# A change to a kernel

A Trainium2 kernel in raw Bass. Each change is traced through the code before it is run; then its result is given, and at the end why.

## The inputs

The reference program's inputs, by name, type and shape:

~~~text
x: float32 [6250, 256]
src: int32 [100000]
dst: int32 [100000]
edge_attr_64: float32 [100000, 64]
L0_gnn_Wq: float32 [256, 256]
L0_gnn_bq: float32 [256]
L0_gnn_Wk: float32 [256, 256]
L0_gnn_bk: float32 [256]
L0_gnn_Wv: float32 [256, 256]
L0_gnn_bv: float32 [256]
L0_gnn_We: float32 [256, 64]
L0_gnn_Wskip: float32 [256, 256]
L0_gnn_bskip: float32 [256]
L0_mix_Wq: float32 [256, 256]
L0_mix_bq: float32 [256]
L0_mix_Wk: float32 [256, 256]
L0_mix_bk: float32 [256]
L0_mix_Wv: float32 [256, 256]
L0_mix_bv: float32 [256]
L0_mix_Wo: float32 [256, 256]
L0_mix_bo: float32 [256]
L0_mix_W1: float32 [256, 1024]
L0_mix_b1: float32 [1024]
L0_mix_W2: float32 [1024, 256]
L0_mix_b2: float32 [256]
L0_mix_ln1_g: float32 [256]
L0_mix_ln1_b: float32 [256]
L0_mix_ln2_g: float32 [256]
L0_mix_ln2_b: float32 [256]
L0_ffn_Wr: float32 [256, 8]
L0_ffn_br: float32 [8]
L0_ffn_W1: float32 [8, 256, 256]
L0_ffn_b1: float32 [8, 256]
L0_ffn_g1: float32 [8, 256]
L0_ffn_be1: float32 [8, 256]
L0_ffn_m1: float32 [8, 256]
L0_ffn_v1: float32 [8, 256]
L0_ffn_W2: float32 [8, 256, 256]
L0_ffn_b2: float32 [8, 256]
L0_ffn_g2: float32 [8, 256]
L0_ffn_be2: float32 [8, 256]
L0_ffn_m2: float32 [8, 256]
L0_ffn_v2: float32 [8, 256]
L0_ffn_Wo: float32 [8, 256, 256]
L0_ffn_bo: float32 [8, 256]
~~~

## The kernel

This version passes the check below. Parts that the changes do not touch are left out, as marked.

~~~python
from contextlib import ExitStack
import numpy as np
import concourse.bass as bass
from concourse import mybir
F32 = mybir.dt.float32
I32 = mybir.dt.int32
F32R = mybir.dt.float32r
ALU = mybir.AluOpType
ACT = mybir.ActivationFunctionType
AX = mybir.AxisListType.X
N, E_, D, ED = 6250, 100000, 256, 64
H, C = 8, 32
T = 125
NT, ET = N // T, E_ // T
BN = 2 * T
NB = N // BN
FF = 1024
NX = 8
LN_EPS, BN_EPS, Z_EPS, S_EPS = 1e-5, 1e-3, 1e-6, 1e-16
EP, E2 = ET // 2, 2 * T
SB = 18
STEPS = NB * SB
SU = 6
SI = STEPS // SU
assert STEPS >= EP + NT - 1 and SB % SU == 0
RK, R, RA = 9, 6, 3
CH = 16
CE = E_ // CH
CT = ET // CH
RW = H + 2
PV = D + H
LAGD = 3
LAGQ = 4
LAGP = 2
LAG = 2
KV = 128 + H // 2
LAGS = 4
WALK = STEPS + LAGQ + SU
BIG = 1.0e30
SCALE = float(C) ** -0.5
R_GNN, R_MKV, R_BO, R_B2, R_G1, R_E1, R_G2, R_E2, R_BR = 0, 1024, 1536, 1792, 2048, 2304, 2560, 2816, 3072
ROWS = 3080
C_BQ, C_B1, C_G1, C_E1, C_FF = 0, 2, 10, 12, 14
COLS = C_FF + 10 * 16
def wait(eng, sem, value):
    if isinstance(value, int) and value <= 0:
        return
    eng.wait_ge(sem, value)
class Order:
    def __init__(self, eng, sem):
        self.eng, self.sem, self.n = eng, sem, 0
    def __call__(self, ins):
        self.n += 1
        ins.then_inc(self.sem, 1)
        self.eng.wait_ge(self.sem, self.n)
    def reset(self):
        self.eng.sem_clear(self.sem)
        self.n = 0
def build(nc, a, out):
    ctx = ExitStack()
    with ctx:
        def sb(name, shape, dt=F32):
            return ctx.enter_context(nc.sbuf_tensor(name, shape, dt))
        def sem(name):
            return ctx.enter_context(nc.semaphore(name))
        def dram(name, shape, dt=F32):
            return nc.dram_tensor(name, shape, dt).ap()
# ... lines 68 to 74 left out
        with early:
            weights = early.enter_context(nc.sbuf_tensor("weights", [128, 12288], F32))
            region_r = early.enter_context(nc.sbuf_tensor("region_r", [128, ET * (RW + 2) + ROWS], F32))
            region_s = early.enter_context(nc.sbuf_tensor("region_s", [128, 11400], F32))
# ... lines 79 to 107 left out
        ksum = sb("ksum", [128, 2])
# ... lines 109 to 193 left out
        fh = carve(None, 2, 2, BN)
        fh1h, fh1l, fh2h, fh2l = (parts_h[:, i] for i in range(4))
        fw = carve(None, 2, 2, NX, parts=T)
        fwt = carve(None, 2, BN, parts=NX)
        fyb = carve(None, 2, 2, D, parts=T)
        psum = ctx.enter_context(nc.psum_tensor("psum", [128, 8, 512], F32))
# ... lines 200 to 233 left out
        f_in = [sem(f"f_in{u}") for u in range(2)]
        f_xn, f_t, f_tc, f_lg, f_sm, f_ex, f_w = sem("f_xn"), sem("f_t"), sem("f_tc"), sem("f_lg"), sem("f_sm"), sem("f_ex"), sem("f_w")
        f_wt, f_wtc, f_h1, f_r1, f_h2, f_r2, f_y, f_ya = (
            sem("f_wt"), sem("f_wtc"), sem("f_h1"), sem("f_r1"), sem("f_h2"), sem("f_r2"), sem("f_y"), sem("f_ya"))
        f_bo, f_bo_done, f_outr = sem("f_bo"), sem("f_bo_done"), sem("f_outr")
        f_wh, f_wl, f_xh, f_r1h, f_r2h = sem("f_wh"), sem("f_wl"), sem("f_xh"), sem("f_r1h"), sem("f_r2h")
        f_stored = [sem(f"f_stored{u}") for u in range(2)]
        CONST_A, CONST_B = 16 * 6, 16 * 9
        block = ctx.enter_context(nc.Block())
        def node_rows(t_expr, k=1):
            return bass.ds(t_expr * T, k * T)
        def tile_pair(ref, place):
            return ref[:, bass.ds(place, 2, CH), :]
        def twice(eng, n, body, order=()):
            body(0, 0)
            body(1, 1)
            for o in order:
                o.reset()
            with eng.Fori(1, n // 2) as it:
                body(it * 2, 0)
                body(it * 2 + 1, 1)
                for o in order:
                    o.reset()
            if n % 2:
                body(n - 1, 0)
                for o in order:
                    o.reset()
        @block.sync
        def _(sp):
# ... lines 263 to 281 left out
            def store_a(t, u):
                sp.wait_ge(xnt_ready, t + 1)
                sp.wait_ge(xnb_ready, t + 1)
                sp.dma_start(xn_d[node_rows(t), :], xnb[:, u, :]).then_inc(a_stored[u], 16)
                sp.dma_start(xnt_d[:, :, node_rows(t)].rearrange("c p n -> p c n"), xnt[:, u]).then_inc(a_stored[u], 16)
                sp.wait_ge(gnn_out, t + 1)
                for i, tab in enumerate((k_tab, v_tab)):
                    sp.dma_start(tab[node_rows(t), :], kv[:, u, i * D:(i + 1) * D]).then_inc(a_stored[u], 16)
                sp.dma_start(skip_d[node_rows(t), :], skp[:, u, :]).then_inc(a_stored[u], 16)
# ... lines 291 to 304 left out
            def load_mix(b, u):
                wait(sp, m_x1, b - 1)
                sp.dma_start(mxt[:, u], xnt_d[:, :, bass.ds(b * BN, BN)].rearrange("c p n -> p c n")).then_inc(m_in[u], 16)
                sp.dma_start(mxn[:, u], xn_d[bass.ds(b * BN, BN), :].rearrange("(t p) d -> p t d", p=T)).then_inc(m_in[u], 16)
            def load_skip(b):
                wait(sp, m_outr, b)
                sp.dma_start(mres[:, :, :], skip_d[bass.ds(b * BN, BN), :].rearrange("(t p) d -> p t d", p=T)).then_inc(m_res_in, 16)
# ... lines 312 to 315 left out
            def load_dst(k, ra, reg):
                i = sp.snap(reg, min_val=0, max_val=EP - 1)
                wait(sp, hott_ready, k - RA + 1)
                sp.dma_start(dstb[:, ra, :], dst_all[bass.ds(i * E2, E2)].partition_broadcast(T)).then_inc(dstb_in[ra], 16)
            def b_body(b, u):
                load_mix(b, u)
                for s in range(SB):
# ... lines 323 to 328 left out
                    sp.dma_start(att_b[:, ra, :], a["attr_p"][:, bass.ds(i * T, T)]).then_inc(att_in[ra], 16)
                    if s >= LAGD or not (isinstance(b, int) and b == 0):
                        load_dst(k - LAGD, ra, late[s % SU])
                    if s == 0 and not (isinstance(b, int) and b < 2):
                        load_skip(b - 2)
                    if s == 11 and not (isinstance(b, int) and b < 2):
                        store_mix(b - 2)
            def store_mix(b):
                sp.wait_ge(m_outr, b + 1)
                sp.dma_start(res_d[bass.ds(b * BN, BN), :].rearrange("(t p) d -> p t d", p=T), mout[:, :, :]).then_inc(m_stored, 16)
            with nc.allow_non_contiguous_dma(reason="one row to every partition"):
                twice(sp, NB, b_body)
                sp.load(late, walk[0:1, 0, STEPS:STEPS + SU])
                for s in range(LAGD):
                    load_dst(STEPS - LAGD + s, s % RA, late[s])
            for b in (NB - 2, NB - 1):
                load_skip(b)
                store_mix(b)
            sp.wait_ge(score_done, STEPS)
            for i, name in enumerate(("w_x1", "w_x2", "w_xo")):
                sp.dma_start(wx[i].rearrange("p e c n -> p (e c) n"),
                             a[name].rearrange("(k p) n -> p k n", p=128)).then_inc(c_ff, 16)
            sp.wait_ge(m_stored, 16 * NB)
            dst_flat = a["dst"].rearrange("(c n) -> c n", c=CH)
            with nc.allow_non_contiguous_dma(reason="replicates dst over the heads"):
# ... lines 354 to 365 left out
            def d_body(it):
                sp.load(regs, walk[0:1, 0, bass.ds(it * SU + LAGD, SU)])
                for s in range(SU):
                    k, ra = it * SU + s, s % RA
                    i = sp.snap(regs[s], min_val=0, max_val=EP - 1)
                    wait(sp, ev_done, k - RA + 1)
                    sp.dma_start(att_d[:, ra, :], a["attr_p"][:, bass.ds(i * T, T)]).then_inc(attv_in[ra], 16)
# ... lines 373 to 375 left out
            sp.wait_ge(acc_done, STEPS)
            def load_res(b, u):
                if not (isinstance(b, int) and b < 2):
                    sp.wait_ge(f_xn, b - 1)
                sp.dma_start(fres[:, u], res_d[bass.ds(b * BN, BN), :].rearrange("(t p) d -> p t d", p=T)).then_inc(f_in[u], 16)
            def store_out(b, u):
                sp.wait_ge(f_outr, b + 1)
                sp.dma_start(out[bass.ds(b * BN, BN), :].rearrange("(t p) d -> p t d", p=T), fyb[:, u]).then_inc(f_stored[u], 16)
            load_res(0, 0)
            load_res(1, 1)
            def e_body(b, u):
                store_out(b, u)
                load_res(b + 2, u)
            e_body(0, 0)
            e_body(1, 1)
            with sp.Fori(1, (NB - 2) // 2) as it:
                e_body(it * 2, 0)
                e_body(it * 2 + 1, 1)
            e_body(NB - 3, 0)
            store_out(NB - 2, 1)
            store_out(NB - 1, 0)
            sp.wait_ge(f_stored[0], 16 * ((NB + 1) // 2))
            sp.wait_ge(f_stored[1], 16 * (NB // 2))
        @block.gpsimd
        def _(pool):
            pool.dma_start(wz[:, :], a["dst_last"].broadcast_to((SI, EP))).then_inc(last_in, 16)
            nc.gpsimd.iota(wi[:, :], [[T, EP]], base=0, channel_multiplier=0).then_inc(walk_steps, 1)
            nc.gpsimd.iota(walk_k[:, 0:SU], [[T, SU]], base=0, channel_multiplier=T * SU).then_inc(walk_steps, 1)
            nc.gpsimd.iota(walk_k[:, SU:2 * SU], [[1, SU]], base=0, channel_multiplier=SU).then_inc(walk_steps, 1)
            nc.gpsimd.iota(node_i[:, :], [[0, 1]], base=0, channel_multiplier=1).then_inc(walk_steps, 1)
            pool.dma_start(src_t[:, :], a["src_t"]).then_inc(c_walk, 16)
            pool.dma_start(dst_t[:, :], a["dst_t"]).then_inc(c_walk, 16)
            pool.wait_ge(skip_row_ready, 1)
            def a_body(t, u):
                pool.wait_ge(xn_ready, t + 1)
                if not (isinstance(t, int) and t < 2):
                    pool.wait_ge(a_stored[u], (t - u) * 40)
                nc.gpsimd.tensor_tensor(xnb[:, u, :], xn[:, u, :], rows[:, R_BO:R_BO + D], ALU.add)
                x_t = x_all[:, bass.ds(t, 1), :].rearrange("p o d -> p (o d)")
                nc.gpsimd.tensor_tensor(x_t, x_t, skip_row, ALU.add).then_inc(xnb_ready, 1)
            twice(pool, NT, a_body)
            for u in range(2):
                pool.wait_ge(a_stored[u], 16 * 5 * (NT // 2))
            def b_body(b):
                for s in range(SB):
                    k, r = b * SB + s, s % RK
                    pool.wait_ge(e_copied, k + 1)
                    pool.sem_inc(gather_go, 1)
                    for w in range(2):
                        nc.gpsimd.indirect_dma_start(
                            kg[r][:, w, :], None, k_tab, bass.IndirectOffsetOnAxis(idx[:, r, w:w + 1], 0), compute_op=ALU.add
                        ).then_inc(gathered[r], 16)
            b_body(0)
            with pool.Fori(1, NB) as b:
                b_body(b)
            def d_body(it):
                for s in range(SU):
                    pool.wait_ge(meta_ready, it * SU + s + 1)
                    pool.sem_inc(gather_go, 1)
                    for w in range(2):
                        nc.gpsimd.indirect_dma_start(
                            vg[:, s, w, :], None, v_tab,
                            bass.IndirectOffsetOnAxis(pv[:, s, w, D + H + 1:D + RW].bitcast(I32), 0), compute_op=ALU.add
                        ).then_inc(v_in[s], 16)
            d_body(0)
            with pool.Fori(1, SI) as it:
                d_body(it)
        @block.tensor
        def _(pe):
# ... lines 445 to 449 left out
            def turn(t, u):
                pe.wait_ge(xn_ready, t + 1)
                wait(pe, xnt_ready, t - 1)
                for c in range(2):
                    last = tr(psum[:, u, c * T:(c + 1) * T], xn[:, u, c * 128:(c + 1) * 128], ident[0:T, 0:T])
                last.then_inc(xn_turned, 1)
            def state(t, u):
                pe.wait_ge(kphi_ready, t + 1)
                for c in range(2):
                    last = mm(psum[:, 6 + c, 0:129], kphi[:, u, c * 128:(c + 1) * 128], vone[:, u, c, :],
                              start=False, stop=False)
                last.then_inc(state_done, 1)
            def a_body(t, u, first=False, last_tile=False):
                pe.wait_ge(xnt_ready, t + 1)
                for half, (read, done) in enumerate(((sq_read, sq_done), (gnn_out, kv_done))):
# ... lines 465 to 468 left out
                    last.then_inc(done, 1)
                if not last_tile:
                    turn(t + 1, 1 - u)
                wait(pe, kphi_ready, t - 1)
                for c in range(2):
                    last = mm(psum[0:T, 4 + u, :], xnt[:, u, c, :], wmkv[:, c, :], start=(c == 0), stop=(c == 1))
                last.then_inc(mkv_done, 1)
                if not first:
                    state(t - 1, 1 - u)
            turn(0, 0)
# ... lines 479 to 491 left out
            def eproj(k, s, turn_of, sets, att, there, done, copied):
                pe.wait_ge(there[s % RA], turn_of * 16)
                wait(pe, copied, k - sets + 1)
                for w in range(2):
                    last = mm(psum[0:T, s % sets * 2 + w, 0:D], att[:, s % RA, :],
                              we[:, w, :], start=True, stop=True)
                last.then_inc(done, 1)
            def qprod(k, s, reg):
                j = pe.snap(reg, min_val=0, max_val=NT - 1)
                pe.wait_ge(hott_ready, k + 1)
                wait(pe, mult_done, k - 1)
                for w in range(2):
                    last = mm(psum[0:T, 2 + s % 2, w * D:(w + 1) * D], hott[:, s % 2, w * T:(w + 1) * T],
                              q_all[:, bass.ds(j, 1), :].rearrange("p o d -> p (o d)"), start=True, stop=True)
                last.then_inc(q_done, 1)
            def mix(b, u, g):
                kind = g[0]
                if kind == "q":
                    o = g[1]
                    if o == 0:
                        pe.wait_ge(m_in[u], (b // 2 + 1) * 32 if isinstance(b, int) else (b - u) * 16 + 32)
                        wait(pe, m_x1, b)
                    for c in range(2):
# ... lines 515 to 544 left out
                elif kind == "up":
# ... lines 546 to 549 left out
                    if n == 2:
                        wait(pe, m_y_read, b)
                    if o == 0 and pair >= 2:
                        pe.wait_ge(m_hr, b * 4 + pair - 1)
                    for c in range(2):
                        last = mm(psum[:, 5 + pair % 2, o * BN:(o + 1) * BN], wm1[:, c, n * 128:(n + 1) * 128], mx1t[:, c, :],
                                  start=(c == 0), stop=(c == 1))
                    if o == 1:
                        last.then_inc(m_h, 1)
                elif kind == "down":
                    if g[1] == 0:
                        pe.wait_ge(m_hr, b * 4 + 4)
# ... lines 562 to 573 left out
            def b_body(b, u):
                for s in range(SB):
                    k = b * SB + s
                    if s % SU == 0:
                        pe.load(regs, walk[0:1, 1, bass.ds(k, SU)])
                    eproj(k, s, b * (SB // RA) + s // RA + 1, 1, att_b, att_in, e_done, e_copied)
                    if s >= LAGQ or not (isinstance(b, int) and b == 0):
                        qprod(k - LAGQ, s, regs[s % SU])
                    if s in late_at and not (isinstance(b, int) and b == 0):
                        mix(b - 1, 1 - u, late_at[s])
                    if s in mix_at:
                        mix(b, u, mix_at[s])
            twice(pe, NB, b_body)
            pe.load(regs, walk[0:1, 1, STEPS:STEPS + SU])
            for s in range(LAGQ):
                qprod(STEPS - LAGQ + s, s, regs[s])
            for g in late_at.values():
                mix(NB - 1, 0, g)
            pe.wait_ge(score_done, STEPS)
            for bt in range(CT):
# ... lines 594 to 602 left out
            def sums(k, s):
                pe.wait_ge(pv_ready, k + 1)
                bank = psum[0:T, 4 + s % 2, 0:PV]
                wait(pe, acc_done, k - 1)
                for w in range(2):
                    last = mm(bank, hot[:, s % RA, w, :], pv[:, s, w, 0:PV], start=(w == 0), stop=(w == 1))
                last.then_inc(sum_done, 1)
            def d_body(it):
                for s in range(SU):
                    k = it * SU + s
                    eproj(k, s, it * (SU // RA) + s // RA + 1, 2, att_d, attv_in, ev_done, meta_ready)
                    if s >= LAGS or not (isinstance(it, int) and it == 0):
                        sums(k - LAGS, (s - LAGS) % SU)
            d_body(0)
# ... lines 617 to 621 left out
            pe.wait_ge(acc_done, STEPS)
            def prelude(b, u):
                pe.wait_ge(f_xn, b + 1)
                wait(pe, f_tc, b)
                for t in range(2):
                    for c in range(2):
                        last = tr(psum[:, 6, c * BN + t * T:c * BN + (t + 1) * T], fxn[:, t, c * 128:(c + 1) * 128], ident[0:T, 0:T])
                last.then_inc(f_t, 1)
            def mm3(to, lhs, rhs, start, stop):
                mm(to, lhs[0], rhs[0], start=start, stop=False)
                mm(to, lhs[0], rhs[1], start=False, stop=False)
                return mm(to, lhs[1], rhs[0], start=False, stop=stop)
            def split_weights(b, e, i):
                if isinstance(b, int) and b == 0:
                    pe.wait_ge(f_wl, 1 + e * 3 + i + 1)
            def layer1(b, u, e):
                n = b * NX + e
                wait(pe, f_r1h, n - 1)
                split_weights(b, e, 0)
                for o in range(2):
                    for c in range(2):
                        last = mm3(psum[:, e % 2, o * BN:(o + 1) * BN], [w[0][:, e, c, o * 128:(o + 1) * 128] for w in (wxh, wxl)],
                                   [x[:, u, c, :] for x in (fxh, fxl)], c == 0, c == 1)
                last.then_inc(f_h1, 1)
            def layer2(b, u, e):
                n = b * NX + e
                pe.wait_ge(f_r1, n + 1)
                wait(pe, f_r2h, n - 1)
                split_weights(b, e, 1)
                for o in range(2):
                    for c in range(2):
                        last = mm3(psum[:, 2 + e % 2, o * BN:(o + 1) * BN], [w[1][:, e, c, o * 128:(o + 1) * 128] for w in (wxh, wxl)],
                                   [x[:, e % 2, c, :] for x in (fh1h, fh1l)], c == 0, c == 1)
                last.then_inc(f_h2, 1)
            def layer3(b, u, e):
                n = b * NX + e
                pe.wait_ge(f_r2, n + 1)
                wait(pe, f_ya, n - 1)
                split_weights(b, e, 2)
                for t in range(2):
                    for c in range(2):
                        last = mm3(psum[0:T, 4 + e % 2, t * D:(t + 1) * D], [x[:, e % 2, c, t * T:(t + 1) * T] for x in (fh2h, fh2l)],
                                   [w[2][:, e, c, :] for w in (wxh, wxl)], c == 0, c == 1)
                last.then_inc(f_y, 1)
            def router(b, u):
                pe.wait_ge(f_tc, b + 1)
                wait(pe, f_bo, b)
                if isinstance(b, int) and b == 0:
                    pe.wait_ge(f_wl, 1)
                for t in range(2):
                    for c in range(2):
                        last = mm3(psum[0:T, 7, t * NX:(t + 1) * NX], [x[:, u, c, t * T:(t + 1) * T] for x in (fxh, fxl)],
                                   [wr_h[:, c, :], wr_l[:, c, :]], c == 0, c == 1)
                last.then_inc(f_lg, 1)
            def weights_t(b, u):
                pe.wait_ge(f_w, b + 1)
                for t in range(2):
                    last = tr(psum[0:NX, 7, 256 + t * T:256 + (t + 1) * T], fw[:, u, t, :], ident[0:T, 0:T])
                last.then_inc(f_wt, 1)
            def bias_out(b, u):
                pe.wait_ge(f_wtc, b + 1)
                for t in range(2):
                    last = mm(psum[0:T, 7, t * D:(t + 1) * D], fwt[:, u, t * T:(t + 1) * T], bo_e[:, :], start=True, stop=True)
                last.then_inc(f_bo_done, 1)
            def e_body(b, u, last_block=False):
                router(b, u)
                for e in range(NX + 2):
                    if e < NX:
                        layer1(b, u, e)
                    if 1 <= e <= NX:
                        layer2(b, u, e - 1)
                    if e == 2:
                        bias_out(b, u)
                    if e >= 2:
                        layer3(b, u, e - 2)
                    if e == 1:
                        weights_t(b, u)
                    if e == 7 and not last_block:
                        prelude(b + 1, 1 - u)
            prelude(0, 0)
            e_body(0, 0)
            e_body(1, 1)
            with pe.Fori(1, NB // 2) as it:
                e_body(it * 2, 0)
                e_body(it * 2 + 1, 1)
            e_body(NB - 1, 0, last_block=True)
        @block.scalar
        def _(act):
            copy, fn = nc.scalar.copy, nc.scalar.activation
            order = Order(act, act_o)
            def a_body(t, u):
                act.wait_ge(xn_turned, t + 1)
                wait(act, mkv_done, t - 1)
                if not (isinstance(t, int) and t < 2):
                    act.wait_ge(a_stored[u], (t - u) * 40)
                copy(xnt[:, u].rearrange("p c n -> p (c n)"), psum[:, u, 0:2 * T]).then_inc(xnt_ready, 1)
                if not (isinstance(t, int) and t == 0):
                    phi_k(t - 1, 1 - u)
            def phi_k(t, u):
                act.wait_ge(kt_ready, t + 1)
                wait(act, kphi_ready, t - 1)
                fn(krelu[:, u, :], kt[:, u, :], ACT.Relu)
                fn(kexp[:, u, :], kt[:, u, :], ACT.Exp).then_inc(kexp_ready, 1)
# ... lines 725 to 732 left out
            def start_edges(k, s, reg):
                i = act.snap(reg, min_val=0, max_val=EP - 1)
                wait(act, red_done, k - RK + 1)
                copy(idx[:, s % RK, :], src_t[:, bass.ds(i * 2, 2)])
                act.wait_ge(e_done, k + 1)
                copy(kg[s % RK], psum[0:T, 0:2, 0:D]).then_inc(e_copied, 1)
            def one_hot(k, s, turn_of):
                act.wait_ge(dstb_in[s % RA], turn_of * 16)
                wait(act, q_done, k - 1)
                order(fn(hott[:, s % 2, :], dstb[:, s % RA, :], ACT.Abs, bias=jneg[:, bass.ds(k, 1)]))
                fn(hott[:, s % 2, :], hott[:, s % 2, :], ACT.Relu, bias=1.0, scale=-1.0).then_inc(hott_ready, 1)
            def mix(b, g):
                if g == "phi":
# ... lines 746 to 749 left out
                    last.then_inc(m_exp, 1)
                elif g == "turn":
                    act.wait_ge(m_att, b + 1)
                    copy(mat[:, :, :].rearrange("p c n -> p (c n)"), psum[:, 4, 0:2 * BN]).then_inc(m_at, 1)
                elif g == "turn1":
                    act.wait_ge(m_t, b + 1)
                    for c in range(2):
                        last = fn(mx1t[:, c, :], psum[:, 4, c * BN:(c + 1) * BN], ACT.Identity,
                                  scale=cols[:, C_G1 + c:C_G1 + c + 1], bias=cols[:, C_E1 + c:C_E1 + c + 1])
                    last.then_inc(m_tc, 1)
                else:
                    pair = g
                    act.wait_ge(m_h, b * 4 + pair + 1)
# ... lines 763 to 768 left out
            def b_body(b, u):
                for s in range(SB):
                    k = b * SB + s
                    if s % SU == 0:
                        act.load(regs, walk[0:1, 0, bass.ds(k + LAGD, SU)])
                    start_edges(k, s, regs[s % SU])
                    if s >= LAGD or not (isinstance(b, int) and b == 0):
                        one_hot(k - LAGD, (s - LAGD) % SB, b * (SB // RA) + s // RA)
                    if s in mix_at:
                        mix(b, mix_at[s])
                    if s in late_at and not (isinstance(b, int) and b == 0):
                        mix(b - 1, late_at[s])
            twice(act, NB, b_body, (order,))
            for s in range(LAGD):
                one_hot(STEPS - LAGD + s, SB - LAGD + s, STEPS // RA)
            for g in late_at.values():
                mix(NB - 1, g)
            order.reset()
            act.wait_ge(score_done, STEPS)
# ... lines 788 to 798 left out
            def d_body(it):
                act.load(regs, walk[0:1, 2, bass.ds(it * SU + LAGP, SU)])
                for s in range(SU):
                    k = it * SU + s
                    place = act.snap(regs[s], min_val=0, max_val=ET - CH - 1)
                    wait(act, sum_done, k - R + 1)
                    copy(pv[:, s, :, D:D + RW], tile_pair(rec, place))
                    act.wait_ge(ev_done, k + 1)
                    copy(vg[:, s, :, :], psum[0:T, s % 2 * 2:s % 2 * 2 + 2, 0:D]).then_inc(meta_ready, 1)
            d_body(0)
            with act.Fori(1, SI) as it:
                d_body(it)
            act.wait_ge(acc_done, STEPS)
            def turned_x(b, u):
                act.wait_ge(f_t, b + 1)
                if not (isinstance(b, int) and b < 2):
                    act.wait_ge(f_h1, (b - 1) * NX)
                copy(fxh[:, u].rearrange("p c n -> p (c n)"), psum[:, 6, 0:2 * BN]).then_inc(f_xh, 1)
            def upper_weights(e):
                for i in range(3):
                    copy(wxh[i][:, e].rearrange("p c n -> p (c n)"), wx[i][:, e].rearrange("p c n -> p (c n)")).then_inc(f_wh, 1)
            def relu(done, used, low, ready, bk, to, layer, b, e):
                n = b * NX + e
                act.wait_ge(done, n + 1)
                wait(act, low, n)
                for o in range(2):
                    col = e * 2 + o
                    last = fn(fh[:, layer, o, :], psum[:, bk + e % 2, o * BN:(o + 1) * BN], ACT.Relu,
                              bias=bns[:, layer, 1, col:col + 1], scale=bns[:, layer, 0, col:col + 1])
                order(last)
                wait(act, used, n - 1)
                copy(to[:, e % 2].rearrange("p c n -> p (c n)"), fh[:, layer].rearrange("p c n -> p (c n)")).then_inc(ready, 1)
            def e_body(b, u, last_block=False):
                for e in range(NX + 1):
                    if isinstance(b, int) and b == 0 and e < NX - 2:
                        upper_weights(e + 2)
                    if e < NX:
                        relu(f_h1, f_h2, f_r1, f_r1h, 0, fh1h, 0, b, e)
                    if e == 0:
                        act.wait_ge(f_sm, b + 1)
                        fn(fsm[:, u, 0:16], fsm[:, u, 0:16], ACT.Exp).then_inc(f_ex, 1)
                    if e >= 1:
                        relu(f_h2, f_y, f_r2, f_r2h, 2, fh2h, 1, b, e - 1)
                    if e == 1:
                        act.wait_ge(f_wt, b + 1)
                        copy(fwt[:, u, :], psum[0:NX, 7, 256:256 + BN]).then_inc(f_wtc, 1)
                    if e == 7 and not last_block:
                        turned_x(b + 1, 1 - u)
            act.wait_ge(c_ff, 48)
            copy(wr_h[:, :, :], wr[:, :, :]).then_inc(f_wh, 1)
            upper_weights(0)
            upper_weights(1)
            act.wait_ge(bn_ready, 2)
            turned_x(0, 0)
            e_body(0, 0)
            e_body(1, 1)
            order.reset()
            with act.Fori(1, NB // 2) as it:
                e_body(it * 2, 0)
                e_body(it * 2 + 1, 1)
                order.reset()
            e_body(NB - 1, 0, last_block=True)
        @block.vector
        def _(dve):
            tt, ts, stt = nc.vector.tensor_tensor, nc.vector.tensor_scalar, nc.vector.scalar_tensor_tensor
            order = Order(dve, dve_o)
            def signal(ins, sem, value):
                ins.then_inc(sem, 1)
                dve.wait_ge(sem, value)
            def root_start(x, eps, y):
                order(ts(x, x, eps, None, ALU.add))
                order(ts(y.bitcast(I32), x.bitcast(I32), 1, None, ALU.logical_shift_right))
                order(ts(y.bitcast(I32), y.bitcast(I32), -1.0, float(0x5F3759DF), ALU.mult, ALU.add))
            def root_step(x, y, t):
                order(stt(t, y, 0.5, y, ALU.mult, ALU.mult))
                order(tt(t, t, x, ALU.mult))
                order(stt(y, t, 1.5, y, ALU.subtract, ALU.mult, reverse0=True))
            def rsqrt(x, eps, y, t):
                root_start(x, eps, y)
                for _ in range(3):
                    root_step(x, y, t)
            var, root, scratch = stats[:, :, 7:8], stats[:, :, 8:9], stats[:, :, 9:10]
            def norm_stats(x):
                for t in range(2):
                    i = nc.vector.bn_stats(stats[:, t, 0:6], x[:, t, :])
                order(i)
                for t in range(2):
                    i = nc.vector.bn_aggr(stats[:, t, 6:8], stats[:, t, 0:6])
                order(i)
            def norm_apply(x, to):
                for t in range(2):
                    i = ts(to[:, t, :], x[:, t, :], stats[:, t, 6:7], stats[:, t, 8:9], ALU.subtract, ALU.mult)
                return i
            def norm2(x, to):
                norm_stats(x)
                rsqrt(var, LN_EPS, root, scratch)
                return norm_apply(x, to)
            def row2(at):
                return rows[:, at:at + D].unsqueeze(1).broadcast_to((T, 2, D))
            nc.vector.memset(we[:, :, :].rearrange("p w d -> p (w d)"), 0.0).then_inc(we_zero, 1)
            nc.vector.memset(zero, 0.0)
# ... lines 900 to 922 left out
            def ln(t, u):
                wait(dve, xn_turned, t - 1)
                wait(dve, xnb_ready, t - 1)
                one, st = bass.ds(t, 1), xstat[:, bass.ds(t, 1), :].rearrange("p o k -> p (o k)")
                ts(xn[:, u, :], x_all[:, one, :].rearrange("p o d -> p (o d)"), st[:, 0:1], st[:, 2:3],
                   ALU.subtract, ALU.mult).then_inc(xn_ready, 1)
            def phi_k(t, u):
                dve.wait_ge(kexp_ready, t + 1)
                wait(dve, state_done, t - 1)
                stt(kphi[:, u, :], kexp[:, u, :], 1.0, krelu[:, u, :], ALU.min, ALU.add).then_inc(kphi_ready, 1)
            def tables(t, u):
                dve.wait_ge(sq_done, t + 1)
                dve.wait_ge(xnb_ready, t + 1)
                if not (isinstance(t, int) and t < 2):
                    dve.wait_ge(a_stored[u], (t - u) * 40)
                x_t = x_all[:, bass.ds(t, 1), :].rearrange("p o d -> p (o d)")
# ... lines 939 to 947 left out
            def a_body(t, u, last_tile=False):
                if not last_tile:
                    ln(t + 1, 1 - u)
                if not (isinstance(t, int) and t == 0):
                    phi_k(t - 1, 1 - u)
                tables(t, u)
# ... lines 954 to 989 left out
            def multiply(k, s, turn_of):
                dve.wait_ge(gathered[s % RK], turn_of * 32)
                dve.wait_ge(q_done, k + 1)
                flat = kg[s % RK].rearrange("p w d -> p (w d)")
                tt(flat, flat, psum[0:T, 2 + s % 2, :], ALU.mult).then_inc(mult_done, 1)
            def total(k, s):
                dve.wait_ge(mult_done, k + 1)
                wait(dve, score_done, k - 2)
                nc.vector.tensor_reduce(part[:, s % 3, :], kg[s % RK].rearrange("p w (h c) -> p (w h) c", c=C),
                                        AX, ALU.add).then_inc(red_done, 1)
            def keep(k, s, reg):
                to = tile_pair(score_rows, dve.snap(reg, min_val=0, max_val=ET - CH - 1))
                dve.wait_ge(red_done, k + 1)
                wait(dve, score_done, k)
                tt(to, to, part[:, s % 3, :].rearrange("p (w h) -> p w h", w=2), ALU.add).then_inc(score_done, 1)
            def mix(b, u, g):
# ... lines 1006 to 1021 left out
                elif g == "sum1":
                    dve.wait_ge(m_o, b + 1)
                    dve.wait_ge(m_in[u], (b // 2 + 1) * 32 if isinstance(b, int) else (b - u) * 16 + 32)
                    order(tt(my[:, u], psum[0:T, 7, :].rearrange("p (t d) -> p t d", t=2), mxn[:, u], ALU.add))
                    norm_stats(my[:, u])
# ... lines 1027 to 1120 left out
            def add(k, s, reg):
                j = dve.snap(reg, min_val=0, max_val=NT - 1)
                dve.wait_ge(sum_done, k + 1)
                wait(dve, acc_done, k)
                to = acc[:, bass.ds(j, 1), :].rearrange("p o f -> p (o f)")
                tt(to, to, psum[0:T, 4 + s % 2, 0:PV], ALU.add).then_inc(acc_done, 1)
            def d_body(it):
                dve.load(regs, walk[0:1, 1, bass.ds(it * SU + LAGQ - LAG, SU)])
                for s in range(SU):
# ... lines 1130 to 1135 left out
                    tt(pv[:, s, :, 0:D].rearrange("p w (h c) -> p w h c", h=H), vg[:, s].rearrange("p w (h c) -> p w h c", h=H),
                       pv[:, s, :, D:PV].unsqueeze(3).broadcast_to((T, 2, H, C)), ALU.mult).then_inc(pv_ready, 1)
                    if s >= LAG or not (isinstance(it, int) and it == 0):
                        add(k - LAG, s, regs[s])
            d_body(0)
# ... lines 1141 to 1146 left out
            def residual(b, u):
                dve.wait_ge(f_in[u], (b // 2 + 1) * 16 if isinstance(b, int) else (b - u) * 8 + 16)
                wait(dve, f_t, b)
                both = acc[:, bass.ds(b * 2, 2), :]
                rs = fsm[:, u, 16:32].rearrange("p (t h) -> p t h", t=2)
                order(ts(rs, both[:, :, D:PV], S_EPS, None, ALU.add))
                order(nc.vector.reciprocal(rs, rs))
                for t in range(2):
                    one = acc[:, bass.ds(b * 2 + t, 1), :].rearrange("p o f -> p (o f)")
                    i = tt(fgn[:, t, :].rearrange("p (h c) -> p h c", h=H), one[:, 0:D].rearrange("p (h c) -> p h c", h=H),
                           rs[:, t, :].unsqueeze(2).broadcast_to((T, H, C)), ALU.mult)
                order(i)
                order(tt(fx2[:, u], fgn, fres[:, u], ALU.add))
                norm_stats(fx2[:, u])
            def residual_norm(b, u):
                norm_apply(fx2[:, u], fxn).then_inc(f_xn, 1)
            def lower_x(b, u):
                dve.wait_ge(f_xh, b + 1)
                tt(fxl[:, u].rearrange("p c n -> p (c n)"), psum[:, 6, 0:2 * BN],
                   fxh[:, u].rearrange("p c n -> p (c n)").bitcast(F32), ALU.subtract).then_inc(f_tc, 1)
            def lower_weights(e):
                for i in range(3):
                    dve.wait_ge(f_wh, 1 + e * 3 + i + 1)
                    tt(wxl[i][:, e].rearrange("p c n -> p (c n)"), wx[i][:, e].rearrange("p c n -> p (c n)"),
                       wxh[i][:, e].rearrange("p c n -> p (c n)").bitcast(F32), ALU.subtract).then_inc(f_wl, 1)
            def lower(upper_ready, ready, used, up, low, layer, b, e):
                n = b * NX + e
                dve.wait_ge(upper_ready, n + 1)
                wait(dve, used, n - 1)
                tt(low[:, e % 2].rearrange("p c n -> p (c n)"), fh[:, layer].rearrange("p c n -> p (c n)"),
                   up[:, e % 2].rearrange("p c n -> p (c n)").bitcast(F32), ALU.subtract).then_inc(ready, 1)
            logits = [fsm[:, u, 0:16].rearrange("p (t e) -> p t e", t=2) for u in range(2)]
            mx = stats[:, :, 12:13]
            def router(b, u):
                dve.wait_ge(f_lg, b + 1)
                lg = logits[u]
                order(tt(lg, psum[0:T, 7, 0:16].rearrange("p (t e) -> p t e", t=2),
                         rows[:, R_BR:R_BR + NX].unsqueeze(1).broadcast_to((T, 2, NX)), ALU.add))
                order(nc.vector.tensor_reduce(mx, lg, AX, ALU.max))
                tt(lg, lg, mx.broadcast_to((T, 2, NX)), ALU.subtract).then_inc(f_sm, 1)
            def gates(b, u):
                dve.wait_ge(f_ex, b + 1)
                order(nc.vector.tensor_reduce(mx, logits[u], AX, ALU.add))
                order(nc.vector.reciprocal(mx, mx))
                signal(tt(fw[:, u], logits[u], mx.broadcast_to((T, 2, NX)), ALU.mult), f_w, b + 1)
            def bias_out(b, u):
                dve.wait_ge(f_bo_done, b + 1)
                if not (isinstance(b, int) and b < 2):
                    dve.wait_ge(f_stored[u], (b - u) * 8)
                signal(tt(fyb[:, u], psum[0:T, 7, :].rearrange("p (t d) -> p t d", t=2), fx2[:, u], ALU.add), f_bo, b + 1)
            def gate(b, u, e):
                n = b * NX + e
                dve.wait_ge(f_y, n + 1)
                for t in range(2):
                    i = stt(fyb[:, u, t, :], psum[0:T, 4 + e % 2, t * D:(t + 1) * D], fw[:, u, t, e:e + 1], fyb[:, u, t, :],
                            ALU.mult, ALU.add)
                signal(i, f_ya, n + 1)
            def e_body(b, u, last_block=False):
                router(b, u)
                for e in range(NX + 2):
                    if isinstance(b, int) and b == 0 and 1 <= e < NX:
                        lower_weights(e)
                    if e < NX:
                        lower(f_r1h, f_r1, f_h2, fh1h, fh1l, 0, b, e)
                    if e == 0:
                        gates(b, u)
                    if 1 <= e <= NX:
                        lower(f_r2h, f_r2, f_y, fh2h, fh2l, 1, b, e - 1)
                    if e == 2:
                        bias_out(b, u)
                    if e >= 2:
                        gate(b, u, e - 2)
                    if not last_block:
                        if e == 2:
                            residual(b + 1, 1 - u)
                        elif e == 3:
                            root_start(var, LN_EPS, root)
                            root_step(var, root, scratch)
                        elif e == 4:
                            root_step(var, root, scratch)
                            root_step(var, root, scratch)
                        elif e == 5:
                            residual_norm(b + 1, 1 - u)
                        elif e == 8:
                            lower_x(b + 1, 1 - u)
                order(nc.vector.memset(ksum[:, 0:1], 0.0))
                dve.sem_inc(f_outr, 1)
            residual(0, 0)
            rsqrt(var, LN_EPS, root, scratch)
            residual_norm(0, 0)
            dve.wait_ge(f_wh, 1)
            tt(wr_l[:, :, :], wr[:, :, :], wr_h[:, :, :].bitcast(F32), ALU.subtract).then_inc(f_wl, 1)
            lower_weights(0)
            lower_x(0, 0)
            e_body(0, 0)
            e_body(1, 1)
            order.reset()
            with dve.Fori(1, NB // 2) as it:
                e_body(it * 2, 0)
                e_body(it * 2 + 1, 1)
                order.reset()
            e_body(NB - 1, 0, last_block=True)
_OUT = (N, D)
def kernel(**inputs):
    import concourse.bacc as bacc
    from concourse.bass_utils import run_bass_kernel_spmd
    g = {k: np.asarray(v) for k, v in inputs.items()}
    def gnn(n):
        return g["L0_gnn_" + n]
    def mix(n):
        return g["L0_mix_" + n]
    def ffn(n):
        return g["L0_ffn_" + n]
    def columns(v):
        return np.ascontiguousarray(v.reshape(-1, 128).T)
    row = np.concatenate([gnn("bskip"), gnn("bq"), gnn("bk"), gnn("bv"), mix("bk"), mix("bv"), mix("bo"), mix("b2"),
                          mix("ln1_g"), mix("ln1_b"), mix("ln2_g"), mix("ln2_b"), ffn("br")])
    dst = g["dst"].astype(np.int32, copy=False)
    src = g["src"].astype(np.int32, copy=False)
    def by_tile(v):
        return v.reshape(ET, T).T
    arrays = {
        "x": g["x"],
        "dst": dst,
        "src_t": by_tile(src),
        "dst_t": by_tile(dst),
        "dst_last": dst.reshape(EP, E2)[:, E2 - 1].reshape(1, EP),
        "attr_p": g["edge_attr_64"].reshape(EP, 2, T, ED).transpose(1, 3, 0, 2).reshape(2 * ED, EP * T),
        "w_gnn": np.concatenate([gnn("Wskip").T, gnn("Wq").T, gnn("Wk").T, gnn("Wv").T], 1),
        "w_e": np.ascontiguousarray(gnn("We").T),
        "w_mkv": np.concatenate([mix("Wk"), mix("Wv")], 1),
        "w_mq": mix("Wq"), "w_mo": mix("Wo"), "w_m1": mix("W1"), "w_m2": mix("W2"),
        "w_x1": ffn("W1").reshape(NX * D, D), "w_x2": ffn("W2").reshape(NX * D, D), "w_xo": ffn("Wo").reshape(NX * D, D),
        "w_r": ffn("Wr"), "bo_e": ffn("bo"),
        "rows": np.ascontiguousarray(np.broadcast_to(row, (T, ROWS))),
        "cols": np.concatenate([columns(mix("bq")), columns(mix("b1")), columns(mix("ln1_g")), columns(mix("ln1_b"))]
                               + [columns(ffn(n + i)) for i in "12" for n in ("b", "g", "be", "m", "v")], 1),
        "ident": np.eye(128, dtype=np.float32),
        "blockm": np.kron(np.eye(128 // C, dtype=np.float32), np.ones((C, C), np.float32)),
        "iota": np.ascontiguousarray(np.broadcast_to(np.arange(T, dtype=np.float32), (T, T))),
    }
    arrays = {k: np.ascontiguousarray(v) for k, v in arrays.items()}
    from concourse import mybir as _mybir
    nc = bacc.Bacc("TRN2", target_bir_lowering=False, num_devices=1)
    aps = {n: nc.dram_tensor("in_" + n, v.shape, _mybir.dt.from_np(v.dtype), kind="ExternalInput").ap()
           for n, v in arrays.items()}
    out = nc.dram_tensor("out_0", _OUT, F32, kind="ExternalOutput").ap()
    build(nc, aps, out)
    r = run_bass_kernel_spmd(nc, [{"in_" + n: v for n, v in arrays.items()}], core_ids=[0])
    return r.results[0]["out_0"]
~~~

## The check

Each version is built for the chip and then run in the instruction-level simulator with its race detector on. The run must end, and the outputs must be finite and agree with the reference within bounds. A version can fail by a data race, a semaphore race, a deadlock, NaN or inf, wrong values, a read of memory that it has not written, or a refusal by the build. The simulator fills memory that was never written with NaN and refuses most reads of bytes that still belong to an earlier tile. The race detector takes semaphore waits and drains, with what follows from them, as order. Queue order serves between TensorE's matmuls and transposes, except in the row-tile case below; on another engine it does not order a compute instruction's write after an earlier compute instruction's read, whatever the distance. It also counts as data races, when nothing orders them, two engines on one PSUM bank and 32-partition quadrant, reads included; two matmuls from different row tiles of one tiling mode into one bank and quadrant; and two Pool instructions in which different Q7 cores both read or both write the same 16 partitions, the cores being counted from each operand's start partition. A wait on an engine's compute instruction covers its earlier compute instructions. Most reads of SBUF or PSUM bytes last written under another tensor's name are refused, padding included.

## Change 1, to the kernel above

~~~diff
--- before.py
+++ after.py
@@ -244,6 +244,10 @@
             return bass.ds(t_expr * T, k * T)
         def tile_pair(ref, place):
             return ref[:, bass.ds(place, 2, CH), :]
+        def before(b, e, d):
+            if e >= d:
+                return b, e - d
+            return None if isinstance(b, int) and b == 0 else (b - 1, e - d + NX)
         def twice(eng, n, body, order=()):
             body(0, 0)
             body(1, 1)
@@ -643,7 +647,7 @@
                         last = mm3(psum[:, e % 2, o * BN:(o + 1) * BN], [w[0][:, e, c, o * 128:(o + 1) * 128] for w in (wxh, wxl)],
                                    [x[:, u, c, :] for x in (fxh, fxl)], c == 0, c == 1)
                 last.then_inc(f_h1, 1)
-            def layer2(b, u, e):
+            def layer2(b, e):
                 n = b * NX + e
                 pe.wait_ge(f_r1, n + 1)
                 wait(pe, f_r2h, n - 1)
@@ -653,7 +657,7 @@
                         last = mm3(psum[:, 2 + e % 2, o * BN:(o + 1) * BN], [w[1][:, e, c, o * 128:(o + 1) * 128] for w in (wxh, wxl)],
                                    [x[:, e % 2, c, :] for x in (fh1h, fh1l)], c == 0, c == 1)
                 last.then_inc(f_h2, 1)
-            def layer3(b, u, e):
+            def layer3(b, e):
                 n = b * NX + e
                 pe.wait_ge(f_r2, n + 1)
                 wait(pe, f_ya, n - 1)
@@ -684,27 +688,31 @@
                     last = mm(psum[0:T, 7, t * D:(t + 1) * D], fwt[:, u, t * T:(t + 1) * T], bo_e[:, :], start=True, stop=True)
                 last.then_inc(f_bo_done, 1)
             def e_body(b, u, last_block=False):
-                router(b, u)
-                for e in range(NX + 2):
-                    if e < NX:
-                        layer1(b, u, e)
-                    if 1 <= e <= NX:
-                        layer2(b, u, e - 1)
+                for e in range(NX):
+                    layer1(b, u, e)
+                    if before(b, e, 1):
+                        layer2(*before(b, e, 1))
+                    if e == 1:
+                        weights_t(b, u)
+                    if before(b, e, 2):
+                        layer3(*before(b, e, 2))
                     if e == 2:
                         bias_out(b, u)
-                    if e >= 2:
-                        layer3(b, u, e - 2)
-                    if e == 1:
-                        weights_t(b, u)
+                    if e == 6 and not last_block:
+                        prelude(b + 1, 1 - u)
                     if e == 7 and not last_block:
-                        prelude(b + 1, 1 - u)
+                        router(b + 1, 1 - u)
             prelude(0, 0)
+            router(0, 0)
             e_body(0, 0)
             e_body(1, 1)
             with pe.Fori(1, NB // 2) as it:
                 e_body(it * 2, 0)
                 e_body(it * 2 + 1, 1)
             e_body(NB - 1, 0, last_block=True)
+            layer2(NB - 1, NX - 1)
+            layer3(NB - 1, NX - 2)
+            layer3(NB - 1, NX - 1)
         @block.scalar
         def _(act):
             copy, fn = nc.scalar.copy, nc.scalar.activation
@@ -812,6 +820,7 @@
             def turned_x(b, u):
                 act.wait_ge(f_t, b + 1)
                 if not (isinstance(b, int) and b < 2):
+                    act.wait_ge(f_lg, b)
                     act.wait_ge(f_h1, (b - 1) * NX)
                 copy(fxh[:, u].rearrange("p c n -> p (c n)"), psum[:, 6, 0:2 * BN]).then_inc(f_xh, 1)
             def upper_weights(e):
@@ -829,20 +838,19 @@
                 wait(act, used, n - 1)
                 copy(to[:, e % 2].rearrange("p c n -> p (c n)"), fh[:, layer].rearrange("p c n -> p (c n)")).then_inc(ready, 1)
             def e_body(b, u, last_block=False):
-                for e in range(NX + 1):
+                for e in range(NX):
                     if isinstance(b, int) and b == 0 and e < NX - 2:
                         upper_weights(e + 2)
-                    if e < NX:
-                        relu(f_h1, f_h2, f_r1, f_r1h, 0, fh1h, 0, b, e)
+                    relu(f_h1, f_h2, f_r1, f_r1h, 0, fh1h, 0, b, e)
                     if e == 0:
                         act.wait_ge(f_sm, b + 1)
                         fn(fsm[:, u, 0:16], fsm[:, u, 0:16], ACT.Exp).then_inc(f_ex, 1)
-                    if e >= 1:
-                        relu(f_h2, f_y, f_r2, f_r2h, 2, fh2h, 1, b, e - 1)
+                    if before(b, e, 1):
+                        relu(f_h2, f_y, f_r2, f_r2h, 2, fh2h, 1, *before(b, e, 1))
                     if e == 1:
                         act.wait_ge(f_wt, b + 1)
                         copy(fwt[:, u, :], psum[0:NX, 7, 256:256 + BN]).then_inc(f_wtc, 1)
-                    if e == 7 and not last_block:
+                    if e == 6 and not last_block:
                         turned_x(b + 1, 1 - u)
             act.wait_ge(c_ff, 48)
             copy(wr_h[:, :, :], wr[:, :, :]).then_inc(f_wh, 1)
@@ -858,6 +866,7 @@
                 e_body(it * 2 + 1, 1)
                 order.reset()
             e_body(NB - 1, 0, last_block=True)
+            relu(f_h2, f_y, f_r2, f_r2h, 2, fh2h, 1, NB - 1, NX - 1)
         @block.vector
         def _(dve):
             tt, ts, stt = nc.vector.tensor_tensor, nc.vector.tensor_scalar, nc.vector.scalar_tensor_tensor
@@ -1194,7 +1203,7 @@
                 if not (isinstance(b, int) and b < 2):
                     dve.wait_ge(f_stored[u], (b - u) * 8)
                 signal(tt(fyb[:, u], psum[0:T, 7, :].rearrange("p (t d) -> p t d", t=2), fx2[:, u], ALU.add), f_bo, b + 1)
-            def gate(b, u, e):
+            def gate(b, e, u):
                 n = b * NX + e
                 dve.wait_ge(f_y, n + 1)
                 for t in range(2):
@@ -1202,22 +1211,24 @@
                             ALU.mult, ALU.add)
                 signal(i, f_ya, n + 1)
             def e_body(b, u, last_block=False):
-                router(b, u)
-                for e in range(NX + 2):
-                    if isinstance(b, int) and b == 0 and 1 <= e < NX:
+                for e in range(NX):
+                    if before(b, e, 3):
+                        gate(*before(b, e, 3), u if e >= 3 else 1 - u)
+                    if e == 2 and before(b, e, 3):
+                        stored(b - 1)
+                    if e == 0:
+                        router(b, u)
+                    if isinstance(b, int) and b == 0 and e >= 1:
                         lower_weights(e)
-                    if e < NX:
-                        lower(f_r1h, f_r1, f_h2, fh1h, fh1l, 0, b, e)
+                    lower(f_r1h, f_r1, f_h2, fh1h, fh1l, 0, b, e)
                     if e == 0:
                         gates(b, u)
-                    if 1 <= e <= NX:
-                        lower(f_r2h, f_r2, f_y, fh2h, fh2l, 1, b, e - 1)
+                    if before(b, e, 1):
+                        lower(f_r2h, f_r2, f_y, fh2h, fh2l, 1, *before(b, e, 1))
                     if e == 2:
                         bias_out(b, u)
-                    if e >= 2:
-                        gate(b, u, e - 2)
                     if not last_block:
-                        if e == 2:
+                        if e == 1:
                             residual(b + 1, 1 - u)
                         elif e == 3:
                             root_start(var, LN_EPS, root)
@@ -1227,9 +1238,10 @@
                             root_step(var, root, scratch)
                         elif e == 5:
                             residual_norm(b + 1, 1 - u)
-                        elif e == 8:
+                        elif e == 6:
                             lower_x(b + 1, 1 - u)
-                order(nc.vector.memset(ksum[:, 0:1], 0.0))
+            def stored(b):
+                dve.wait_ge(f_ya, b * NX + NX)
                 dve.sem_inc(f_outr, 1)
             residual(0, 0)
             rsqrt(var, LN_EPS, root, scratch)
@@ -1246,6 +1258,10 @@
                 e_body(it * 2 + 1, 1)
                 order.reset()
             e_body(NB - 1, 0, last_block=True)
+            lower(f_r2h, f_r2, f_y, fh2h, fh2l, 1, NB - 1, NX - 1)
+            for e in range(NX - 3, NX):
+                gate(NB - 1, e, 0)
+            stored(NB - 1)
 _OUT = (N, D)
 def kernel(**inputs):
     import concourse.bacc as bacc
~~~

### Trace

**Step 1. The hunks in order.**
- Helper `before(b, e, d)`: maps expert slot e and lag d to (block, expert), giving None at block 0 with e < d.
- PE `layer2` and `layer3`: drop parameter `u`. Banks 2/3 and 4/5 and semaphores f_h2, f_y are unchanged.
- PE `e_body`: 8 trips instead of 10. Layers 2 and 3 of the previous block run in the next block's first trips. `prelude(b+1)` (bank 6) moves to e=6 and `router(b+1)` (bank 7) to e=7, with `router(0, 0)` before the blocks and three tail calls after.
- ACT `turned_x`: extra wait on f_lg.
- ACT `e_body`: 8 trips, relu of layer 2 carried over, `turned_x` at e=6, one tail relu.
- DVE `gate`: parameters reordered to (b, e, u).
- DVE `e_body`: `gate` lags by 3 and runs first, `stored(b - 1)` sits at e=2, `residual(b+1)` moves from e=2 to e=1, `lower_x` from 8 to 6.
- DVE `stored`: replaces the ordered memset of `ksum` before `sem_inc(f_outr, 1)`.
- DVE tail: one `lower`, three `gate`s, `stored(NB - 1)`.
- The sync engine's code is in no hunk.

**Step 2. Does `before` give the right indices?** At b=0, e=0, d=1 it gives None and the call is skipped. At b=1, e=0, d=1 it gives (0, 7), so n = 7. At b=1, e=2, d=3 it gives (0, 7). With an expression b, `isinstance` is false and it gives (b-1, e-d+8). Layer 2 of (0, 7) calls `split_weights(0, 7, 1)`, which waits f_wl >= 24, and layer 3 waits 25; DVE makes 1 + 24 increments by block 0, e=7. `gate(*before(b, e, 3), u if e >= 3 else 1 - u)` passes the previous block's u for e < 3. The indices hold.

**Step 3. Block 0 on the engines: can it finish?** PE at e=6 runs `prelude(1, 1)`, which waits f_xn >= 2. DVE gives that at e=5 in `residual_norm(1, 1)`. Before it, DVE needs f_y >= 3 for `gate(0, 2)`, which PE produces at its e=4, then f_r1h >= 6 and f_r2h >= 5, which depend on PE's layer1(0, 5) and layer2(0, 4) at e=5. None of these needs PE's e=6.

DVE's `residual(1, 1)` at e=1 waits f_in[1] >= 16, met by the initial `load_res(1, 1)`. ACT's `turned_x(1, 1)` at e=6 waits f_t >= 2, after PE's prelude. DVE's `lower_x(1, 1)` at e=6 waits f_xh >= 2, and PE's `router(1, 1)` at e=7 waits f_tc >= 2 and f_bo >= 1; `bias_out(0)` gave the latter at e=2. Block 0 runs through, with gates 0 to 4 done.

**Step 4. Do the moved accesses collide in PSUM during block 0?** Bank 6: PE writes after `wait(pe, f_tc, b)`, ACT reads after f_t, DVE reads after f_xh, so the three are chained. Bank 7: the router matmul of block 1 follows f_bo >= 1, the signal of DVE's read in `bias_out`; `weights_t` follows f_w, which follows DVE's read of the logits; PE's `bias_out` follows f_wtc. The Trainium skill's PSUM page asks for guarding by bank and quadrant, and these waits do that. Closed by `wait(pe, f_bo, b)`.

**Step 5. Is `fxn` or `fx2` overwritten early by the earlier `residual`?** `residual(1, 1)` writes `fx2[:, 1]` while `bias_out(0)` reads `fx2[:, 0]`: different halves. `fxn` is rewritten only after `wait(dve, f_t, b)` with b=1, so prelude(0) has read it. `mx` is column 12 of `stats`, apart from columns 0 to 9. No clash.

**Step 6. Does `stored` lose an order with the memset?** The old `order(memset)` made DVE wait for its own work. Now `dve.wait_ge(f_ya, b * NX + NX)` precedes `sem_inc(f_outr, 1)`. The increment of f_ya sits on the second `stt` of `gate(b, 7)`, and a wait on it covers the earlier ones. The order to the store is kept. What changed is its time: f_outr reaches b+1 only in block b+1 at e=2.

**Step 7. Who waits for f_outr, and is that compatible with `residual` at e=1?** The sync engine's queue, unchanged, is `load_res(0, 0)`, `load_res(1, 1)`, then `e_body(0, 0)`, which is `store_out(b, u)` followed by `load_res(b + 2, u)`. The first thing in `store_out(0, 0)` is `sp.wait_ge(f_outr, 1)`. So the load of block 2 into `fres[:, 0]` is issued only after f_outr >= 1.

DVE in `e_body(1, 1)`:
- e=0: `gate(0, 5, 0)`, router(1), lower, gates, lower of (0, 7).
- e=1: `gate(0, 6, 0)`, lower of (1, 1), lower of (1, 0), then `residual(2, 0)`.
- e=2: `gate(0, 7, 0)`, then `stored(0)`, the first increment of f_outr.

`residual(2, 0)` begins with `dve.wait_ge(f_in[u], (b // 2 + 1) * 16 ...)`, that is f_in[0] >= 32. The initial load gave f_in[0] = 16. The missing 16 comes only from `load_res(2, 0)`, which stands behind `sp.wait_ge(f_outr, 1)`. That increment stands in DVE's stream behind the wait for f_in[0].

**Step 8. Can anything break the circle?** `f_in` is incremented only in `load_res`; f_outr only in `stored`. The two other calls of `stored` are later still in DVE's stream. `load_res(2, 0)` itself would pass its own `sp.wait_ge(f_xn, 1)`, since f_xn is 2 by then, but the queue does not reach it. The wait is a sequencer step in program order on each engine, so neither can skip ahead.

The former code had `residual(2)` in block 1 at e=2 with f_outr = 1 already given at the end of block 0, so the load was free to go. Moving the increment past the end of the block reversed that. The circle holds on every schedule.

**Step 9. The remaining places, briefly.** In the printed loops `turned_x` for b >= 2 waits f_lg >= b and f_h1 >= (b-1)*8, covering both the router's and layer 1's reads of `fxh[:, u]` from block b-2. The PE tail runs layer2(24, 7), layer3(24, 6), layer3(24, 7), matched by ACT's relu and DVE's `lower` and gates 5 to 7. The `order` semaphores are cleared after their last waited value. New operands are the same kinds as before. The lines left out of `carve` do not bear on the circle.

**Step 10. Forecast.** No race or bad value was found in block 0 or in block 1 up to e=1. The certain fault is the circular wait: DVE waits f_in[0] >= 32 in block 1 at e=1, the sync engine waits f_outr >= 1, and each holds the other's increment. PE and ACT then starve behind DVE. The run is expected to stop there without writing any row of the output.

Verdict before the run: it deadlocks (chance of passing: 2 in 100).

### Result

The version deadlocked.

~~~text
DeadlockException: Deadlock detected!
simulate(): machine quiescent with 7 timeline(s) still parked — deadlock:
  Core 0: DVE waits for SP, SP waits for DVE.
  The program has branches, so an instruction said to be still to come may never run.
  Core 0: DVE is stuck at I-13462 (EventSemaphore, just before kernel.py:1161): f_in0 (Sem210) is 16 and must be >= 32. SP I-2001 (DMACopy, kernel.py:384) would add 16, but comes 1 instruction after I-1999, where SP is stuck; 2 more instructions would add to it.
  Core 0: SP is stuck at I-1999 (DMACopy, kernel.py:387): f_outr (Sem229) is 0 and must be >= 1. DVE I-13483 (EventSemaphore, just before kernel.py:1185) would add 1, but comes 13 instructions after I-13462, where DVE is stuck; 4 more instructions would add to it.
  Core 0: ACT is stuck at I-9742 (Activation, kernel.py:835): f_r1 (Sem222) is 10 and must be >= 11. DVE I-13486 (TensorTensor, kernel.py:1185) would add 1, but comes 15 instructions after I-13462, where DVE is stuck; 29 more instructions would add to it.
  Core 0: PL is stuck at I-14106 (EventSemaphore): barrier_Pool_Activation_PE_DVE_SP_gather (Sem96) is 0 and must be >= 4. ACT I-14097 (Drain, just after kernel.py:839) would add 1, but comes 333 instructions after I-9742, where ACT is stuck; 3 more instructions would add to it.
  Core 0: PE is stuck at I-5493 (EventSemaphore, just before kernel.py:635): f_r1 (Sem222) is 10 and must be >= 11. DVE I-13486 (TensorTensor, kernel.py:1185) would add 1, but comes 15 instructions after I-13462, where DVE is stuck; 29 more instructions would add to it.
~~~

## Trying a fix

Step 7 found it: DVE's f_in0 at 16 of 32 is `residual(2, 0)`, SP's f_outr at 0 of 1 is `store_out(0, 0)`. The load must be issued before that store; `wait_ge(f_xn, b - 1)` already guards `fres`, so the queue order in sync's `e_body` suffices.

~~~diff
--- before.py
+++ after.py
@@ -389,6 +389,6 @@
             load_res(1, 1)
             def e_body(b, u):
+                load_res(b + 2, u)
                 store_out(b, u)
-                load_res(b + 2, u)
             e_body(0, 0)
             e_body(1, 1)
~~~

Load b + 1 now stands behind store b - 2, whose f_outr >= b - 1 comes in block b - 1 at e=2, before `residual(b + 1)` in block b. Load b + 2 waits f_xn >= b + 1, after `residual(b)` read the same half of `fres`, so neither data nor the f_in count races. Stores still precede the f_stored waits. The remaining risk is a fault in later blocks or the tail that the stop hid. Chance of passing: 90 in 100.

The patched version passed the check.

The run confirms that the new queue order opens the circle and that no second fault lay behind it in the simulator; the patched version was not run on a chip. The patch cures the fault and gives up no part of the change: f_xn >= b + 1 comes before f_outr >= b + 1. "The load must be issued before that store" is too strong: `residual` back at e=2, after `stored(b - 1)`, would also open it, by taking back a line. No other printed place needs mending.

## Why change 1 failed

The rule comes from the code and the message: each engine passes its own waits in program order, so a wait must not stand ahead of an instruction of the same engine on which its increment depends. Before the change, the increment at the end of each block stood ahead of the next block's `residual`. A chip would hang too (not run): the waits alone close the circle, and the Trainium skill's page on debugging hangs lists unsatisfiable semaphore waits as a cause.

The trace in hindsight. Steps 7 and 8 decided it.

Step 8 is false in "The two other calls of `stored` are later still": after the instruction of the first increment four more stand in DVE's stream, as the message says (two in the loop body, one in the last block, one in the tail), from two call sites in all. Step 6 is false in "f_outr reaches b+1 only in block b+1 at e=2": for b = NB - 1 it is raised by `stored(NB - 1)` after the last block. Step 8 is also false in "Moving the increment past the end of the block reversed that": `stored(0)` comes before the place at e=2 where `residual(2, 0)` stood, so it took the move of `residual` to e=1 as well. None of these touches the verdict.

The result also settles step 10's starving: ACT and PE both wait for f_r1 >= 11. For the later blocks, the patched version's pass bears out steps 4, 5 and 9 in the simulator only.

To carry over. When a software pipeline delays a done signal past a block's end or advances a load's consumer, list the loads that the DMA queue holds behind that signal's wait, and check that the engine that gives the signal does not first wait for one of those loads.
